# Hidden layers of the MLP moved to split float32r matmuls held in reused attention buffers, with a small reorder in the ScalarE attention phase

A Trainium2 kernel in raw Bass, reviewed for correctness before it was run.

## The reference

~~~python
import numpy as np
import jax
import jax.numpy as jnp
def _softmax(x, axis=-1):
    return jax.nn.softmax(x, axis=axis)
def _gelu(x):
    return jax.nn.gelu(x, approximate=True)
def _silu(x):
    return jax.nn.silu(x)
def _sigmoid(x):
    return jax.nn.sigmoid(x)
def _layernorm(x, axis=-1, eps=1e-05):
    m = jnp.mean(x, axis=axis, keepdims=True)
    v = jnp.var(x, axis=axis, keepdims=True)
    return (x - m) / jnp.sqrt(v + eps)
def _scatter_add(tgt, idx, src, axis=0):
    return tgt.at[idx].add(src)
def _segment_sum(src, seg, n):
    return jax.ops.segment_sum(src, seg, n)
kernel_name = 'mk_adj_ffn_d2_adj_r2_287ffd'
def setup_inputs(seed: int=0):
    np.random.seed(seed)
    _w = jnp.asarray
    def _rec_inputs():
        import jax
        import jax.numpy as jnp
        _gk = jax.random.key(seed)
        x = -0.0003929 + 0.9999 * jax.random.normal(jax.random.fold_in(_gk, 1), (32, 256, 256), jnp.float32)
        _w = (1.0 + jnp.arange(256, dtype=jnp.float32)) ** (-0.5)
        _w = _w / _w.mean()
        _pij = jnp.clip(0.0078125 * _w[:, None] * _w[None, :], 0.0, 1.0)
        _a = jax.random.uniform(jax.random.fold_in(_gk, 2), (256, 256)) < _pij
        _a = jnp.logical_or(_a, jnp.eye(256, dtype=bool))
        _af = _a.astype(jnp.float32)
        _af = _af * jax.random.uniform(jax.random.fold_in(_gk, 3), (256, 256), jnp.float32, 0.05, 1)
        adj = _af
        return (x, adj)
    x, adj = _rec_inputs()
    def _L0_gnn_setup():
        import jax, jax.numpy as jnp
        import numpy as np
        B, N, D, O = (8, 2048, 256, 256)
        key = jax.random.key(seed)
        k1, k2, k3, k4 = jax.random.split(key, 4)
        x = jax.random.normal(k1, (B, N, D), dtype=jnp.float32)
        adj = jax.random.uniform(k2, (N, N), dtype=jnp.float32)
        weight = jax.random.normal(k3, (D, O), dtype=jnp.float32) * 0.02
        bias = jax.random.normal(k4, (O,), dtype=jnp.float32) * 0.02
        return {'x': x, 'adj': adj, 'weight': weight, 'bias': bias}
    _L0_gnn_all = _L0_gnn_setup()
    _L0_gnn_in = {k: v for k, v in _L0_gnn_all.items() if k in ('weight', 'bias')}
    del _L0_gnn_all
    def _L0_ffn_setup():
        import jax, jax.numpy as jnp
        import numpy as np
        FP8_MAX = 448.0
        K, N = (256, 256)
        key = jax.random.key(seed)
        kx, kw = jax.random.split(key)
        x = jax.random.normal(kx, (8, 4096, K), dtype=jnp.float32)
        weight = jax.random.normal(kw, (K, N), dtype=jnp.float32) * 0.02
        return {'x': x, 'weight': weight}
    _L0_ffn_all = _L0_ffn_setup()
    _L0_ffn_in = {k: v for k, v in _L0_ffn_all.items() if k in ('weight',)}
    del _L0_ffn_all
    def _L1_gnn_setup():
        import jax, jax.numpy as jnp
        import numpy as np
        B, N, D = (8, 1024, 256)
        key = jax.random.key(seed)
        k1, k2, k3, k4, k5 = jax.random.split(key, 5)
        neuron_states = jax.random.normal(k1, (B, N, D), dtype=jnp.float32)
        adjacency = jax.random.randint(k2, (N, N), 0, 2).astype(jnp.float32)
        scale = 1.0 / np.sqrt(D)
        Wq = jax.random.normal(k3, (D, D), dtype=jnp.float32) * scale
        Wk = jax.random.normal(k4, (D, D), dtype=jnp.float32) * scale
        Wv = jax.random.normal(k5, (D, D), dtype=jnp.float32) * scale
        return {'neuron_states': neuron_states, 'adjacency': adjacency, 'Wq': Wq, 'Wk': Wk, 'Wv': Wv}
    _L1_gnn_all = _L1_gnn_setup()
    _L1_gnn_in = {k: v for k, v in _L1_gnn_all.items() if k in ('Wq', 'Wk', 'Wv')}
    del _L1_gnn_all
    def _L1_ffn_setup():
        import jax, jax.numpy as jnp
        import numpy as np
        MARK_AX = 0
        OP_MUL = 1
        OPCODE_BASE = 2
        ALU_LO, ALU_HI = (64, 80)
        AX_CARRY_LO, AX_CARRY_HI = (96, 112)
        OUTPUT_LO, OUTPUT_HI = (128, 144)
        NIB_A, NIB_B, RESULT, OP_START = (0, 1, 2, 3)
        GE_DIM = 160
        N_POS = 8
        N_LAYERS = 7
        OPCODE = 27
        def _decode_nibble(x16):
            return jnp.argmax(x16 > 0.5, axis=-1).astype(x16.dtype)
        key = jax.random.key(seed)
        k1, k2, k3 = jax.random.split(key, 3)
        x_bd = jax.random.uniform(k1, (4, 4096, 256), dtype=jnp.float32)
        W = jax.random.normal(k2, (N_LAYERS, GE_DIM, GE_DIM), dtype=jnp.float32) * 0.05
        b = jax.random.normal(k3, (N_LAYERS, GE_DIM), dtype=jnp.float32) * 0.01
        return {'x_bd': x_bd, 'W': W, 'b': b}
    _L1_ffn_all = _L1_ffn_setup()
    _L1_ffn_in = {k: v for k, v in _L1_ffn_all.items() if k in ('W', 'b')}
    del _L1_ffn_all
    return {'x': x, 'adj': adj, 'L0_gnn_weight': _L0_gnn_in['weight'], 'L0_gnn_bias': _L0_gnn_in['bias'], 'L0_ffn_weight': _L0_ffn_in['weight'], 'L1_gnn_Wq': _L1_gnn_in['Wq'], 'L1_gnn_Wk': _L1_gnn_in['Wk'], 'L1_gnn_Wv': _L1_gnn_in['Wv'], 'L1_ffn_W': _L1_ffn_in['W'], 'L1_ffn_b': _L1_ffn_in['b']}
def reference(x, adj, L0_gnn_weight, L0_gnn_bias, L0_ffn_weight, L1_gnn_Wq, L1_gnn_Wk, L1_gnn_Wv, L1_ffn_W, L1_ffn_b):
    import jax
    import jax.numpy as jnp
    def _L0_gnn_ref(x, adj, weight, bias):
        import jax, jax.numpy as jnp
        import numpy as np
        B, N, D, O = (8, 2048, 256, 256)
        y = jnp.einsum('nm,bmd->bnd', adj, x)
        out = jnp.einsum('bnd,do->bno', y, weight) + bias
        return out
    def _L0_ffn_ref(x, weight):
        import jax, jax.numpy as jnp
        import numpy as np
        FP8_MAX = 448.0
        K, N = (256, 256)
        B, S, _ = x.shape
        x2d = x.reshape(-1, K)
        x_amax = jnp.max(jnp.abs(x2d))
        x_scale = FP8_MAX / jnp.maximum(x_amax, 1e-12)
        x_fp8 = jnp.clip(x2d * x_scale, -FP8_MAX, FP8_MAX).astype(jnp.float8_e4m3fn)
        w_amax = jnp.max(jnp.abs(weight))
        w_scale = FP8_MAX / jnp.maximum(w_amax, 1e-12)
        w_fp8 = jnp.clip(weight.T * w_scale, -FP8_MAX, FP8_MAX).astype(jnp.float8_e4m3fn)
        res = jnp.matmul(x_fp8.astype(jnp.float32), w_fp8.astype(jnp.float32).T)
        out = res * (1.0 / x_scale * (1.0 / w_scale))
        return out.reshape(B, S, N).astype(x.dtype)
    def _L1_gnn_ref(neuron_states, adjacency, Wq, Wk, Wv):
        import jax, jax.numpy as jnp
        import numpy as np
        B, N, D = (8, 1024, 256)
        q = jnp.einsum('bnd,ed->bne', neuron_states, Wq)
        k = jnp.einsum('bnd,ed->bne', neuron_states, Wk)
        v = jnp.einsum('bnd,ed->bne', neuron_states, Wv)
        rel = jnp.einsum('bnd,bmd->bnm', q, k)
        rel = adjacency.T[None, :, :] * rel
        rel = rel / jnp.linalg.norm(rel, axis=2, keepdims=True)
        return jnp.einsum('bnm,bmd->bnd', rel, v)
    def _L1_ffn_ref(x_bd, W, b):
        import jax, jax.numpy as jnp
        import numpy as np
        MARK_AX = 0
        OP_MUL = 1
        OPCODE_BASE = 2
        ALU_LO, ALU_HI = (64, 80)
        AX_CARRY_LO, AX_CARRY_HI = (96, 112)
        OUTPUT_LO, OUTPUT_HI = (128, 144)
        NIB_A, NIB_B, RESULT, OP_START = (0, 1, 2, 3)
        GE_DIM = 160
        N_POS = 8
        N_LAYERS = 7
        OPCODE = 27
        def _decode_nibble(x16):
            return jnp.argmax(x16 > 0.5, axis=-1).astype(x16.dtype)
        B, S, D = x_bd.shape
        mask = (x_bd[..., MARK_AX] >= 0.5) & (x_bd[..., OP_MUL] >= 0.5)
        a_lo = _decode_nibble(x_bd[..., ALU_LO:ALU_LO + 16])
        a_hi = _decode_nibble(x_bd[..., ALU_HI:ALU_HI + 16])
        b_lo = _decode_nibble(x_bd[..., AX_CARRY_LO:AX_CARRY_LO + 16])
        b_hi = _decode_nibble(x_bd[..., AX_CARRY_HI:AX_CARRY_HI + 16])
        op_val = x_bd[..., OPCODE_BASE + OPCODE]
        x_ge = jnp.zeros((B, S, N_POS, GE_DIM), dtype=x_bd.dtype)
        x_ge = x_ge.at[..., 0, NIB_A].set(a_lo)
        x_ge = x_ge.at[..., 1, NIB_A].set(a_hi)
        x_ge = x_ge.at[..., 0, NIB_B].set(b_lo)
        x_ge = x_ge.at[..., 1, NIB_B].set(b_hi)
        x_ge = x_ge.at[..., :, OP_START + OPCODE].set(op_val[..., None])
        h = x_ge
        for i in range(N_LAYERS):
            h = jnp.einsum('bspd,ed->bspe', h, W[i]) + b[i]
            if i < N_LAYERS - 1:
                h = jax.nn.relu(h)
        res_lo = jnp.clip(jnp.round(h[..., 0, RESULT]), 0, 15).astype(jnp.int32)
        res_hi = jnp.clip(jnp.round(h[..., 1, RESULT]), 0, 15).astype(jnp.int32)
        m = mask[..., None].astype(x_bd.dtype)
        add_lo = 2.0 * jax.nn.one_hot(res_lo, 16, dtype=x_bd.dtype) * m
        add_hi = 2.0 * jax.nn.one_hot(res_hi, 16, dtype=x_bd.dtype) * m
        out = x_bd.at[..., OUTPUT_LO:OUTPUT_LO + 16].add(add_lo)
        out = out.at[..., OUTPUT_HI:OUTPUT_HI + 16].add(add_hi)
        return out
    x = x + _L0_gnn_ref(_layernorm(x, axis=-1), adj, L0_gnn_weight, L0_gnn_bias)
    x = x + _L0_ffn_ref(_layernorm(x, axis=-1), L0_ffn_weight)
    x = x + _L1_gnn_ref(_layernorm(x, axis=-1), adj, L1_gnn_Wq, L1_gnn_Wk, L1_gnn_Wv)
    x = x + _L1_ffn_ref(_layernorm(x, axis=-1), L1_ffn_W, L1_ffn_b)
    return x
_drawn_inputs = setup_inputs
def setup_inputs(seed=0):
    import zlib
    import numpy as np
    out = dict(_drawn_inputs(seed))
    spreads = {}
    factors = {}
    for name, (base, spread) in spreads.items():
        noise = np.random.default_rng([zlib.crc32(name.encode()), seed]).standard_normal(out[name].shape)
        drawn = base * np.exp(spread * noise) if base else spread * noise
        out[name] = jnp.asarray(drawn.astype(out[name].dtype))
    for name, factor in factors.items():
        out[name] = (out[name] * factor).astype(out[name].dtype)
    return out
~~~

## The kernel before

This version passed the check below.

Parts that the change does not touch are left out, as marked.

~~~python
from contextlib import ExitStack
import concourse.bass as bass
from concourse import mybir
from concourse.alu_op_type import AluOpType as ALU
ACT = mybir.ActivationFunctionType
AX = mybir.AxisListType
F32 = mybir.dt.float32
BF16 = mybir.dt.bfloat16
I32 = mybir.dt.int32
F32R = mybir.dt.float32r
PARTS = ("high", "low")
PRODUCTS = ((0, 0), (0, 1), (1, 0))
P = 128
EPS = 1e-5
FP8_MAX = 448.0
AMAX_FLOOR = 1e-12
MAGIC_SHIFT = float(1 << 20)
MIN_NORMAL = 2.0 ** -6
LEAST_MAGIC = 1.5 * MIN_NORMAL * MAGIC_SHIFT
EXPONENT_BITS = 0x7F800000
HALF_BIT = 0x00400000
SIGN_BIT = -(1 << 31)
INT_MAGIC = float(1 << 23)
MARK_COL, MUL_COL, OPCODE_COL = 0, 1, 29
NIBBLES_COL, NIBBLES = 64, 4
OUTPUT_COL, OUTPUT_W = 128, 32
NIB = 16
GE_A, GE_B, GE_OP, GE_RESULT = 0, 1, 30, 2
N_POS_USED = 2
# ... lines 30 to 39 left out
def adj_ffn_kernel(nc, x, adj, adj_turned, gnn_w, gnn_b, ffn_w, wq, wk, wv_turned, mlp, layers, ge, out):
    B, N, D = x.shape
    LAYERS, GE = layers, ge
    NT = N // P
    DT = D // P
    TILES = B * NT
    UB = 2
    UT = UB * NT
    UNITS = B // UB
    UW = UT * D
    BW = NT * D
    REM = GE - P
    CHUNKS = P // REM
    CW = 512
    SLOTS = CW * CHUNKS // N_POS_USED // P
    GROUP = 16
    GROUPS = TILES // GROUP
    SENT = 2
    HALF = SLOTS // 2
    BLOCKS = TILES // SLOTS
    HID = LAYERS - 2
    RELUS = LAYERS - 1
    NF = NIBBLES + 1
    x_rows = x.rearrange("b (h p) d -> p (b h) d", p=P)
    out_rows = out.rearrange("b (h p) d -> p (b h) d", p=P)
    with ExitStack() as ctx:
        def sb(name, shape, dt=F32):
            return ctx.enter_context(nc.sbuf_tensor(name, shape, dt))
        def sem(name):
            return ctx.enter_context(nc.semaphore(name))
        AHEAD = 3
# ... lines 71 to 130 left out
        psum = ctx.enter_context(nc.psum_tensor("psum", [P, 8, 512], F32))
# ... lines 132 to 152 left out
        sent = small[:, 7 * TILES:7 * TILES + SENT * GROUP].rearrange("p (s f) -> p s f", f=SENT)
        got_back = small[:, 7 * TILES + SENT * GROUP:7 * TILES + (SENT + 1) * GROUP]
        sel = [b[:].rearrange("p (s t) -> p s t", s=GROUP) for b in (buf_w, buf_m)]
        to_tile = [b[:].rearrange("p (s t) -> p s t", s=GROUP) for b in (buf_t, buf_n)]
        prod = buf_r[:]
        room = xn_all[:].rearrange("p t d -> p (t d)")
        taken = [0]
        def take(n):
            taken[0] += n
            return room[:, taken[0] - n:taken[0]]
        f_rows = take(SLOTS * P).rearrange("p (s f) -> p s f", f=P)
        f_t = take(2 * CW).rearrange("p (h c) -> p h c", h=2)
        hid = [take(CW) for _ in range(CHUNKS)]
        hid_r = [take(CW) for _ in range(2)]
        last_sb = take(CW)
        to_part = take(GROUP * P).rearrange("p (s q) -> p s q", s=GROUP)
        to_part_t = [take(GROUP * P // 2).bitcast(BF16).rearrange("p (s q) -> p s q", s=GROUP) for _ in range(2)]
        parcels = take(GROUP * SENT * TILES).rearrange("p (s f t) -> p s f t", s=GROUP, f=SENT)
        arrived = take(SENT * TILES).rearrange("p (f t) -> p f t", f=SENT)
        nibbles_i = take((NIBBLES + 1) * TILES).bitcast(I32).rearrange("p (f t) -> p f t", t=TILES)
        rows_f = take(NF * TILES).rearrange("p (f t) -> p f t", f=NF)
        results = take(TILES // 2).bitcast(BF16)
        digit_i = take(3 * TILES).bitcast(I32).rearrange("p (a t) -> p a t", a=3)
        digit = take(N_POS_USED * TILES).rearrange("p (t a) -> p t a", a=N_POS_USED)
        onehot = take(TILES * OUTPUT_W)
        def unit(buf, k):
            return buf[:, bass.ds(UT * k, UT), :] if not isinstance(k, int) else buf[:, UT * k:UT * (k + 1), :]
        def block_of(rows, j):
            return rows[:, :, bass.ds(SLOTS * j, SLOTS)] if not isinstance(j, int) else rows[:, :, SLOTS * j:SLOTS * (j + 1)]
        def half(buf, k, b):
            t = UT * k + NT * b
# ... lines 184 to 215 left out
        att_done, x3_added = sem("att_done"), sem("x3_added")
        hits_ready, codes_ready, base_ready = sem("hits_ready"), sem("codes_ready"), sem("base_ready")
        base_left, base_right, output_stored = sem("base_left"), sem("base_right"), sem("output_stored")
        mask_step, feats_step, slots_step = sem("mask_step"), sem("feats_step"), sem("slots_step")
        counted, most_ready, most_int, total_int = sem("counted"), sem("most_ready"), sem("most_int"), sem("total_int")
        sums_done, place_step, zeroed = sem("sums_done"), sem("place_step"), sem("zeroed")
        pick_step, onehots, parcels_ready = sem("pick_step"), sem("onehots"), sem("parcels_ready")
        parcels_sent, parcels_in, all_arrived = sem("parcels_sent"), sem("parcels_in"), sem("all_arrived")
        part_turned, part_moved, unpack_step = sem("part_turned"), sem("part_moved"), sem("unpack_step")
        f_ready, all_results, back_onehots = sem("f_ready"), sem("all_results"), sem("back_onehots")
        sent_back, back_step, digit_step = sem("sent_back"), sem("back_step"), sem("digit_step")
        f_turned, f_t_ready = sem("f_turned"), sem("f_t_ready")
        main_done = [sem(f"main{c}_done") for c in range(CHUNKS)]
        hid_ready = [sem(f"hid{c}_ready") for c in range(CHUNKS)]
        rem_done, hid_r_ready = sem("rem_done"), sem("hid_r_ready")
        last_done, last_ready, last_turned = sem("last_done"), sem("last_ready"), sem("last_turned")
        clip_step, all_back, final_step, final_ready = sem("clip_step"), sem("all_back"), sem("final_step"), sem("final_ready")
        def rows_of(w):
            return w.rearrange("(t p) d -> p t d", p=P)
        waited = {}
        def stand_alone(engine, name):
            if name not in waited:
                waited[name] = sem(f"waited_{name}")
            engine.sem_inc(waited[name], 1)
        Y, G = (1, 2), (3, 4)
        QT, QK, FFN, VB, REL, XT, ATT, SS = 0, (1, 2), (3, 4), (5, 6), (1, 2), (3, 4), (5, 6), 7
        PREP = 7
        MAIN, RB, LAST, FT = (1, 2, 3, 4), 5, 0, (6, 7)
        COUNTS, ARRIVE, TURN, BACK = 0, 5, (1, 2, 3, 4), (5, 6)
        block = ctx.enter_context(nc.Block())
        @block.sync
        def _(sp):
            for par in range(2):
                sp.dma_start(unit(x_all, par), unit(x_rows, par)).then_inc(x_loaded[par], 16)
            sp.dma_start(wv_raw.rearrange("p (e d) -> p e d", e=DT), rows_of(wv_turned)).then_inc(wv_loaded, 16)
            sp.dma_start(ffn_w_sb[:], rows_of(ffn_w)).then_inc(ffn_loaded, 16)
            for dst, src in ((wq_sb, wq), (wk_sb, wk), (adj_nat[:], adj)):
                sp.dma_start(dst, rows_of(src)).then_inc(att_loaded, 16)
            sp.dma_start(mlp_sb[:], mlp).then_inc(mlp_loaded, 16)
            with sp.Fori(1, UNITS // 2) as j:
                for par in range(2):
                    sp.wait_ge(x_loaded[par], 16 * j)
                    stand_alone(sp, "sp")
                    sp.dma_start(unit(x_all, 2 * j + par), unit(x_rows, 2 * j + par)).then_inc(x_loaded[par], 16)
            def store(k):
                sp.wait_ge(base_ready, k + 1)
# ... lines 262 to 280 left out
        def _(pool):
# ... lines 282 to 298 left out
            pool.iota(iota_up[:], [[1, NIB]], base=1, channel_multiplier=0,
                      allow_small_or_imprecise_dtypes=True).then_inc(consts_ready, 1)
            pool.wait_ge(gnn_loaded, 32)
            def add_bias(k):
                pool.wait_ge(ln_rows[0], k + 1)
                pool.tensor_tensor(unit(x_all, k), unit(x_all, k),
                                   bias_bc.unsqueeze(1).to_broadcast([P, UT, D]), ALU.add).then_inc(bias_added, 1)
            add_bias(0)
            pool.wait_ge(amax_parts, 1)
            pool.partition_all_reduce(amax[:, 1:2], amax_p[:, 1:2], P, bass.bass_isa.ReduceOp.max).then_inc(amax_ready, 1)
            with pool.Fori(1, UNITS) as k:
                add_bias(k)
            pool.wait_ge(amax_parts, 2)
            pool.partition_all_reduce(amax[:, 0:1], amax_p[:, 0:1], P, bass.bass_isa.ReduceOp.max).then_inc(amax_ready, 1)
            def scale_up(k):
                if after(k, 4):
# ... lines 315 to 319 left out
            def at_least_normal(k):
                pool.wait_ge(exponent_ready, k + 1)
                stand_alone(pool, "pool")
                pool.tensor_scalar(buf_m[:], buf_m[:], LEAST_MAGIC, None, ALU.max).then_inc(magic_ready, 1)
            def rounded(k):
                pool.wait_ge(summed_ready, k + 1)
                if after(k, 1):
                    pool.wait_ge(q_turned, k)
                pool.tensor_tensor(q_rows[:].rearrange("p t d -> p (t d)"), buf_t[:], buf_m[:],
                                   ALU.subtract).then_inc(q_ready, 1)
            def add_rows(k):
                pool.wait_ge(ln_rows[3], k + 1)
                pool.tensor_tensor(unit(x_all, k), unit(x_all, k), unit(xn_all, k), ALU.add).then_inc(base_ready, 1)
            def low_relations(k):
                for b in range(UB):
# ... lines 335 to 366 left out
        def _(act):
# ... lines 368 to 373 left out
            def spread(n, k):
                act.wait_ge(ln_moments[n], k + 1)
                stand_alone(act, "act")
                for i in range(UT):
                    ins = act.activation(xn_all[:, UT * k + i, :], x_all[:, UT * k + i, :], ACT.Square,
                                         bias=nmean[:, i:i + 1], accum_out=squares[:, i:i + 1])
                ins.then_inc(ln_squares[n], 1)
                act.wait_ge(ln_squares[n], k + 1)
                act.activation(std[:, n], squares[:], ACT.Sqrt, scale=1.0 / D, bias=eps[:, 0:1]).then_inc(ln_std[n], 1)
            def scale_rows(n, k):
                act.wait_ge(ln_shift[n], k + 1)
                stand_alone(act, "act")
                for i in range(UT):
                    ins = act.activation(xn_all[:, UT * k + i, :], x_all[:, UT * k + i, :], ACT.Identity,
                                         scale=rstd[:, n, i:i + 1], bias=shift[:, n, i:i + 1])
                ins.then_inc(ln_rows[n], 1)
            act.wait_ge(consts_ready, 1)
            root(0, 0)
            def move_y(k, par, b):
                act.wait_ge(y_done, UB * k + b + 1)
                act.copy(y_t[par][:, b].rearrange("p e n -> p (e n)"), psum[:, Y[b], :]).then_inc(y_moved, 1)
            def phase_a(k, par, final=None):
                nxt2 = final is None or final + 2 < UNITS
                nxt3 = final is None or final + 3 < UNITS
# ... lines 398 to 414 left out
            act.wait_ge(wv_loaded, 16)
            act.copy(wv_t[0][:].rearrange("p e d -> p (e d)"), wv_raw).then_inc(weights_high, 1)
            phase_a(0, 0)
            with act.Fori(0, UNITS // 2 - 2) as j:
# ... lines 419 to 422 left out
            act.wait_ge(prep_done, 1)
            act.copy(qk_w[0][:].rearrange("p e d -> p (e d)"), psum[:, PREP, :]).then_inc(weights_high, 1)
            def scale_up(k):
                if k:
# ... lines 427 to 429 left out
            def rows_b(k):
# ... lines 431 to 433 left out
                for i in range(UT):
                    ins = act.activation(xn_b[:, i, :], x_all[:, UT * k + i, :], ACT.Identity,
                                         scale=rstd[:, 2, i:i + 1], bias=shift[:, 2, i:i + 1])
                ins.then_inc(ln_rows[2], 1)
            def move_q(k):
                act.wait_ge(q_turned, k + 1)
                act.copy(q_t[:].rearrange("p b e n -> p (b e n)"), psum[:, QT, :].bitcast(BF16)).then_inc(q_t_ready, 1)
            def move_xt(k):
                for b in range(UB):
                    act.wait_ge(xt_turned, UB * k + b + 1)
                    act.copy(xn_t[0][:, :, b, :], psum[:, XT[b], :].rearrange("p (e n) -> p e n", e=DT)).then_inc(xt_moved, 1)
            def move_qk(k, e):
                act.wait_ge(qk_done, DT * k + e + 1)
                act.copy(qk_t[0][:, e].rearrange("p b n -> p (b n)"), psum[:, QK[e], :]).then_inc(qk_moved, 1)
            def move_v(k, b):
                act.wait_ge(v_done, UB * k + b + 1)
                act.copy(v_sb[0][:, b].rearrange("p m d -> p (m d)"), psum[:, VB[b], :]).then_inc(v_moved, 1)
            def high_relations(k):
                for b in range(UB):
                    act.wait_ge(rel_masked, UB * k + b + 1)
                    act.copy(rel_t[0][:, b], rel_32[:, b]).then_inc(rel_high, 1)
            def square_relations(k, scaled_later):
                if scaled_later:
# ... lines 457 to 462 left out
            act.wait_ge(scales_ready, 1)
            scale_up(0)
            scale_up(1)
            move_q(0)
            scale_up(2)
            root(2, 0)
            move_q(1)
            move_xt(0)
            root(2, 1)
            def phase_b(k, final=None):
                nxt = final is None or final + 1 < UNITS
                nxt2 = final is None or final + 2 < UNITS
                if nxt:
                    rows_b(k + 1)
                move_qk(k, 0)
                move_qk(k, 1)
                if nxt2:
                    move_q(k + 2)
                if after(k, 1):
                    spread(3, k - 1)
                move_v(k, 0)
                high_relations(k)
                move_v(k, 1)
                if nxt:
                    move_xt(k + 1)
                square_relations(k, final is None or final + AHEAD < UNITS)
                if after(k, 1):
                    scale_rows(3, k - 1)
                if nxt2:
                    root(2, k + 2)
                root_norm(k)
            phase_b(0)
            with act.Fori(1, UNITS - AHEAD) as k:
                phase_b(k)
            for k in range(UNITS - AHEAD, UNITS):
                phase_b(k, final=k)
            root(3, UNITS - 1)
            act.wait_ge(mlp_loaded, 16)
            def relu(dst, src, bias, s):
                act.activation(dst, src, ACT.Relu, bias=bias).then_inc(s, 1)
            def mlp_block(j):
                for h in range(2):
                    act.wait_ge(f_turned, 2 * j + h + 1)
                    act.copy(f_t[:, h, :], psum[:, FT[h], :]).then_inc(f_t_ready, 1)
                for l in range(RELUS):
                    act.wait_ge(rem_done, RELUS * j + l + 1)
                    relu(hid_r[l % 2], psum[:, RB, :], b_rem[:, l:l + 1], hid_r_ready)
                    for c in range(0, CHUNKS, 2):
                        act.wait_ge(main_done[c], RELUS * j + l + 1)
                        relu(hid[c], psum[:, MAIN[c], :], b_main[:, l:l + 1], hid_ready[c])
                act.wait_ge(last_done, j + 1)
                act.activation(last_sb, psum[:, LAST, :], ACT.Identity, bias=b_out[:, 0:1]).then_inc(last_ready, 1)
            def move_part(g, which):
                act.wait_ge(part_turned, g + 1)
                if after(g, 2):
                    act.wait_ge(sent_back, g)
                act.copy(to_part_t[which].rearrange("p s q -> p (s q)"),
                         psum[:, TURN[0]:TURN[-1] + 1, :].rearrange("p b c -> p (b c)")).then_inc(part_moved, 1)
            move_part(0, 0)
            mlp_block(0)
            act.wait_ge(total_int, 1)
            total = act.value_load(total_i[0:1, 0:1])
            with act.If(SLOTS * P < total):
                with act.Fori(1, BLOCKS) as j:
                    with act.If(SLOTS * P * j < total):
# ... lines 528 to 535 left out
        def _(pe):
            pe.wait_ge(adj_loaded, 16)
            pe.wait_ge(gnn_loaded, 32)
            def y_part(k, par):
                pe.wait_ge(ln_rows[0], k + 1)
                for b in range(UB):
# ... lines 542 to 548 left out
                    mm.then_inc(y_done, 1)
            def gnn_part(k, par):
                for b in range(UB):
                    pe.wait_ge(y_moved, UB * k + b + 1)
# ... lines 553 to 688 left out
            def mlp_block(j):
                pe.wait_ge(f_ready, j + 1)
                for h in range(2):
                    for s in range(HALF):
                        mm = pe.transpose(psum[:, FT[h], s * P:(s + 1) * P], f_rows[:, h * HALF + s, :], ident[:])
                    mm.then_inc(f_turned, 1)
                for c in range(CHUNKS):
                    if c % 2 == 0:
                        pe.wait_ge(f_t_ready, 2 * j + c // 2 + 1)
                    pe.matmul(psum[:, MAIN[c], :], w_in_m[:, c % 2, :], f_t[:, c // 2, :],
                              start=True, stop=True).then_inc(main_done[c], 1)
                for c in range(CHUNKS):
                    mm = pe.matmul(psum[REM * c:REM * (c + 1), RB, :], w_in_r[:, c % 2, :], f_t[:, c // 2, :],
                                   start=True, stop=True)
                mm.then_inc(rem_done, 1)
                for l in range(1, HID + 1):
                    done = RELUS * j + l
                    def from_main(c):
                        pe.wait_ge(hid_ready[c], done)
                        pe.matmul(psum[:, MAIN[c], :], w_mm[:, l - 1, :], hid[c], start=True, stop=False)
                    for c in range(CHUNKS - 1):
                        from_main(c)
                    pe.wait_ge(hid_r_ready, done)
                    pe.wait_ge(hid_ready[CHUNKS - 1], done)
                    for c in range(CHUNKS):
                        pe.matmul(psum[REM * c:REM * (c + 1), RB, :], w_mr[:, l - 1, :], hid[c],
                                  start=True, stop=False, skip_group_check=True)
                    pe.matmul(psum[:, RB, :], w_rr[:, l - 1, :], hid_r[(l - 1) % 2], start=False, stop=True,
                              skip_group_check=True).then_inc(rem_done, 1)
                    from_main(CHUNKS - 1)
                    for c in range(CHUNKS):
                        pe.matmul(psum[:, MAIN[c], :], w_rm[:, l - 1, c, :], hid_r[(l - 1) % 2],
                                  start=False, stop=True).then_inc(main_done[c], 1)
                for c in range(CHUNKS):
                    pe.wait_ge(hid_ready[c], RELUS * (j + 1))
                    pe.matmul(psum[REM * c:REM * (c + 1), LAST, :], w6_m[:], hid[c],
                              start=True, stop=False, skip_group_check=True)
                pe.wait_ge(hid_r_ready, RELUS * (j + 1))
                pe.matmul(psum[:, LAST, :], w6_r[:], hid_r[HID % 2], start=False, stop=True,
                          skip_group_check=True).then_inc(last_done, 1)
                pe.wait_ge(last_ready, j + 1)
                for s in range(HALF):
                    mm = pe.transpose(psum[:, FT[0], s * P:(s + 1) * P], last_sb[:, s * P:(s + 1) * P], ident[:])
                mm.then_inc(last_turned, 1)
            pe.wait_ge(counted, 1)
            counts = pos[:, TILES - 1:TILES]
            pe.matmul(psum[:, COUNTS, 0:1], before[:], counts, start=True, stop=True)
            pe.matmul(psum[0:TILES, COUNTS, 1:2], ones[:], counts, start=True, stop=True).then_inc(sums_done, 1)
            def send(g):
                pe.wait_ge(parcels_ready, g + 1)
# ... lines 739 to 785 left out
        def _(dve):
            def moments(n, k, nth=None):
                nth = k if nth is None else nth
                stand_alone(dve, "dve")
                for i in range(UT):
                    ins = dve.bn_stats(stats[:, i], tile_of(x_all, k, i))
                ins.then_inc(ln_stats[n], 1)
                dve.wait_ge(ln_stats[n], nth + 1)
                stand_alone(dve, "dve")
                for i in range(UT):
                    ins = dve.bn_aggr(mv[:, i], stats[:, i])
                ins.then_inc(ln_moments[n], 1)
            def tile_of(buf, k, i):
                return buf[:, UT * k + i, :]
            def normalise(n, k, dst):
                dve.wait_ge(ln_std[n], k + 1)
                dve.reciprocal(rstd[:, n], std[:, n]).then_inc(ln_rstd[n], 1)
                dve.wait_ge(ln_rstd[n], k + 1)
                for i in range(UT):
                    ins = dve.tensor_scalar(dst(i), tile_of(x_all, k, i), mv[:, i, 0:1], rstd[:, n, i:i + 1],
                                            ALU.subtract, ALU.mult)
                ins.then_inc(ln_rows[n], 1)
            def mean(n, k):
                dve.tensor_scalar(nmean[:], sums[:], -1.0 / D, None, ALU.mult).then_inc(ln_moments[n], 1)
            def scale_and_shift(n, k):
                dve.wait_ge(ln_std[n], k + 1)
                if after(k, 1):
                    dve.wait_ge(ln_rows[n], k)
                dve.reciprocal(rstd[:, n], std[:, n]).then_inc(ln_rstd[n], 1)
                dve.wait_ge(ln_rstd[n], k + 1)
                if n == 2:
                    dve.scalar_tensor_tensor(out=shift[:, n], in0=mv[:, :, 0], scalar=-1.0, in1=rstd[:, n],
                                             op0=ALU.mult, op1=ALU.mult).then_inc(ln_shift[n], 1)
                else:
                    dve.tensor_tensor(shift[:, n], nmean[:], rstd[:, n], ALU.mult).then_inc(ln_shift[n], 1)
            def low(dst, src, high, s):
                return dve.tensor_tensor(dst, src, high.bitcast(F32), ALU.subtract).then_inc(s, 1)
            def exponents(m, w):
                return dve.tensor_scalar(m.bitcast(I32), w.bitcast(I32), EXPONENT_BITS, HALF_BIT,
                                         ALU.bitwise_and, ALU.bitwise_or)
            def at_least(m):
                return dve.tensor_scalar(m, m, LEAST_MAGIC, None, ALU.max)
            def round_weight():
                dve.wait_ge(amax_ready, 1)
                dve.wait_ge(consts_ready, 3)
                dve.tensor_scalar(amax[:, 1:2], amax[:, 1:2], AMAX_FLOOR, None, ALU.max).then_inc(wq_step, 1)
                dve.wait_ge(wq_step, 1)
                dve.reciprocal(finv[:, 1:2], amax[:, 1:2]).then_inc(wq_step, 1)
                dve.wait_ge(wq_step, 2)
                dve.tensor_scalar(fscale[:, 1:2], finv[:, 1:2], FP8_MAX, None, ALU.mult).then_inc(wq_step, 1)
                dve.wait_ge(wq_step, 3)
                w_flat = ffn_w_sb[:].rearrange("p e d -> p (e d)")
# ... lines 838 to 844 left out
                dve.scalar_tensor_tensor(out=wc, in0=w_flat, scalar=fscale[:, 1:2], in1=wb,
                                         op0=ALU.mult, op1=ALU.add).then_inc(wq_step, 1)
                dve.wait_ge(wq_step, 7)
                dve.tensor_tensor(ffn_wq[:].rearrange("p e d -> p (e d)"), wc, wb, ALU.subtract).then_inc(ffn_wq_ready, 1)
            def first_norm(k, par, j):
                dve.wait_ge(x_loaded[par], 16 * (j + 1))
                moments(0, k)
            def first_rows(k, par):
                if after(k, 2):
                    dve.wait_ge(y_done, UB * (k - 1))
                normalise(0, k, lambda i: xn_a[par][:, i, :])
            def add_gnn(k):
                dve.wait_ge(bias_added, k + 1)
                for b in range(UB):
                    dve.wait_ge(gnn_done, UB * k + b + 1)
                    for h in range(NT):
                        i = b * NT + h
                        ins = dve.scalar_tensor_tensor(
                            out=tile_of(x_all, k, i), in0=psum[:, G[b], h * D:(h + 1) * D], scalar=1.0,
                            in1=tile_of(x_all, k, i), op0=ALU.mult, op1=ALU.add, accum_out=sums[:, i:i + 1])
                    ins.then_inc(x1_added, 1)
                dve.wait_ge(x1_added, UB * (k + 1))
            def see_amax(k):
                dve.wait_ge(ln_rows[1], k + 1)
                dve.tensor_reduce(column(amax_u, k), unit(xn_all, k).rearrange("p t d -> p (t d)"), AX.X, ALU.max,
                                  apply_absolute_value=True).then_inc(amax_seen, 1)
            def phase_a(k, par, j3, final=None):
                nxt3 = final is None or final + 3 < UNITS
                add_gnn(k)
# ... lines 874 to 887 left out
            for k in range(3):
                first_norm(k, k % 2, k // 2)
                first_rows(k, k % 2)
                if k == 1:
                    dve.wait_ge(ffn_loaded, 16)
                    dve.tensor_reduce(amax_p[:, 1:2], ffn_w_sb[:].rearrange("p e d -> p (e d)"), AX.X, ALU.max,
                                      apply_absolute_value=True).then_inc(amax_parts, 1)
            dve.wait_ge(weights_high, 1)
            low(wv_t[1][:].rearrange("p e d -> p (e d)"), wv_raw, wv_t[0][:].rearrange("p e d -> p (e d)"), weights_low)
# ... lines 897 to 903 left out
            dve.wait_ge(amax_seen, UNITS)
            dve.tensor_reduce(amax_p[:, 0:1], amax_u[:], AX.X, ALU.max).then_inc(amax_parts, 1)
            dve.wait_ge(amax_ready, 2)
            dve.tensor_scalar(amax[:, 0:1], amax[:, 0:1], AMAX_FLOOR, None, ALU.max).then_inc(scale_step, 1)
            dve.wait_ge(scale_step, 1)
            dve.reciprocal(finv[:, 0:1], amax[:, 0:1]).then_inc(scale_step, 1)
# ... lines 910 to 921 left out
            def add_magic(k):
                dve.wait_ge(magic_ready, k + 1)
                dve.scalar_tensor_tensor(out=buf_t[:], in0=unit(xn_all, k).rearrange("p t d -> p (t d)"),
                                         scalar=fscale[:, 0:1], in1=buf_m[:],
                                         op0=ALU.mult, op1=ALU.add).then_inc(summed_ready, 1)
            for k in range(AHEAD - 1):
                take_exponents(k)
# ... lines 929 to 1047 left out
            dve.wait_ge(mask_step, 2)
            dve.tensor_tensor_scan(pos, ones[:], mask[:, 1], 0.0, ALU.mult, ALU.add).then_inc(counted, 1)
            dve.wait_ge(counted, 1)
            dve.tensor_tensor(slot_of, pos, mask[:, 1], ALU.mult).then_inc(slots_step, 1)
            dve.wait_ge(codes_ready, UNITS)
            by_tile = feats[:, 0:NIBBLES, :].rearrange("p f t -> p t f")
            dve.tensor_scalar(by_tile, code, -1.0, float(NIB), ALU.mult, ALU.add).then_inc(feats_step, 1)
            dve.wait_ge(feats_step, 1)
            dve.scalar_tensor_tensor(out=by_tile, in0=code, scalar=0.0, in1=by_tile,
# ... lines 1057 to 1061 left out
            dve.wait_ge(feats_step, 4)
            dve.tensor_reduce(sent_of[:, 0, :], by_tile, AX.X, ALU.add).then_inc(feats_step, 1)
            dve.wait_ge(sums_done, 1)
            dve.tensor_copy(total_i[:], psum[0:1, COUNTS, 1:2]).then_inc(total_int, 1)
            dve.tensor_copy(packed[:, 0:1], psum[:, COUNTS, 0:1]).then_inc(place_step, 1)
            dve.tensor_scalar(used, iota_slot, pos[:, TILES - 1:TILES], None, ALU.is_le).then_inc(place_step, 1)
            dve.wait_ge(place_step, 1)
            dve.tensor_scalar(place_i[:, 0], iota_slot, packed[:, 0:1], -1.0, ALU.add, ALU.add).then_inc(place_step, 1)
            dve.wait_ge(place_step, 3)
            dve.tensor_scalar(place_i[:, 1], place_i[:, 0], P.bit_length() - 1, None,
# ... lines 1072 to 1074 left out
            dve.wait_ge(place_step, 5)
            dve.tensor_scalar(place, place_i, 1.0, None, ALU.add).then_inc(place_step, 1)
            dve.wait_ge(place_step, 6)
            dve.tensor_tensor(place[:, 0], place[:, 0], used, ALU.mult).then_inc(place_step, 1)
# ... lines 1079 to 1086 left out
            def send(g, which):
# ... lines 1088 to 1096 left out
                dve.wait_ge(pick_step, 3 * g + 2)
                dve.tensor_reduce(sent, parcels, AX.X, ALU.add).then_inc(pick_step, 1)
                if after(g, 1):
                    dve.wait_ge(part_turned, 1)
# ... lines 1101 to 1106 left out
            def take_in(g):
                dve.wait_ge(parcels_sent, g + 1)
                came = psum[:, ARRIVE, 0:SENT * TILES].rearrange("p (f t) -> p f t", f=SENT)
                if after(g, 1):
                    dve.wait_ge(parcels_in, g)
                    dve.tensor_tensor(arrived, came, arrived, ALU.add).then_inc(parcels_in, 1)
                else:
                    dve.tensor_copy(arrived, came).then_inc(parcels_in, 1)
# ... lines 1115 to 1123 left out
                        send(g, 1)
                        take_in(g)
            dve.drain().then_inc(all_arrived, 1)
            dve.wait_ge(all_arrived, 1)
            dve.tensor_copy(nibbles_i[:, NIBBLES], arrived[:, 0]).then_inc(unpack_step, 1)
            dve.wait_ge(unpack_step, 1)
            for f in range(NIBBLES):
                dve.tensor_scalar(nibbles_i[:, f], nibbles_i[:, NIBBLES], (NIB.bit_length() - 1) * f, NIB - 1,
                                  ALU.logical_shift_right, ALU.bitwise_and).then_inc(unpack_step, 1)
            dve.tensor_copy(rows_f[:, NIBBLES], arrived[:, 1]).then_inc(unpack_step, 1)
            dve.wait_ge(unpack_step, 1 + NIBBLES)
            dve.tensor_copy(rows_f[:, 0:NIBBLES], nibbles_i[:, 0:NIBBLES]).then_inc(unpack_step, 1)
            dve.wait_ge(unpack_step, 3 + NIBBLES)
            dve.wait_ge(zeroed, 1)
            dve.wait_ge(mlp_loaded, 16)
            def mlp_block(j):
                if after(j, 1):
                    dve.wait_ge(f_turned, 2 * j)
                dve.tensor_copy(f_rows[:, :, 0:NF], block_of(rows_f, j).rearrange("p f s -> p s f")).then_inc(f_ready, 1)
                for l in range(RELUS):
                    for c in range(1, CHUNKS, 2):
                        dve.wait_ge(main_done[c], RELUS * j + l + 1)
                        dve.tensor_scalar(hid[c], psum[:, MAIN[c], :], b_main[:, l:l + 1], 0.0,
                                          ALU.add, ALU.max).then_inc(hid_ready[c], 1)
                dve.wait_ge(last_turned, j + 1)
                got = psum[:, FT[0], :].rearrange("p (s c r) -> p s c r", c=CHUNKS, r=REM)[:, :, :, 0]
                into = found[:].rearrange("p a (h s) -> p s h a", h=2)
                for a in range(N_POS_USED):
                    ins = dve.tensor_scalar(into[:, :, :, a], got[:, :, a:CHUNKS:N_POS_USED], 0.0, float(NIB - 1), ALU.max, ALU.min)
                ins.then_inc(clip_step, 1)
                dve.wait_ge(clip_step, 4 * j + 1)
                dve.tensor_scalar(found[:], found[:], INT_MAGIC, INT_MAGIC, ALU.add, ALU.subtract).then_inc(clip_step, 1)
                dve.wait_ge(clip_step, 4 * j + 2)
                dve.scalar_tensor_tensor(out=packed[:], in0=found[:, 1], scalar=float(NIB), in1=found[:, 0],
                                         op0=ALU.mult, op1=ALU.add).then_inc(clip_step, 1)
                dve.wait_ge(clip_step, 4 * j + 3)
                into = results[:, bass.ds(SLOTS * j, SLOTS)] if not isinstance(j, int) else results[:, 0:SLOTS]
                dve.tensor_scalar(into, packed[:], 1.0, None, ALU.add).then_inc(clip_step, 1)
            mlp_block(0)
            dve.wait_ge(total_int, 1)
# ... lines 1164 to 1169 left out
            def take_back(g, which):
# ... lines 1171 to 1182 left out
                dve.wait_ge(back_step, 5 * g + 1)
                dve.tensor_reduce(got_back.unsqueeze(2), prod_s, AX.X, ALU.add).then_inc(back_step, 1)
                dve.wait_ge(back_step, 5 * g + 2)
                prod_t = prod.rearrange("p (t s) -> p t s", s=GROUP)
                dve.tensor_tensor(prod_t, sel[which].rearrange("p s t -> p t s"),
                                  got_back.unsqueeze(1).to_broadcast([P, TILES, GROUP]), ALU.mult).then_inc(back_step, 1)
                dve.wait_ge(back_step, 5 * g + 3)
                dve.tensor_reduce(back_sum.unsqueeze(2), prod_t, AX.X, ALU.add).then_inc(back_step, 1)
                dve.wait_ge(back_step, 5 * g + 4)
                dve.tensor_tensor(result, result, back_sum, ALU.add).then_inc(back_step, 1)
            take_back(0, 0)
            with dve.If(GROUP < longest):
# ... lines 1195 to 1198 left out
            dve.wait_ge(all_back, 1)
            dve.tensor_scalar(digit_i[:, 2], result, -1.0, None, ALU.add).then_inc(digit_step, 1)
            dve.wait_ge(digit_step, 1)
            dve.tensor_scalar(digit_i[:, 0], digit_i[:, 2], SIGN_BIT | (NIB - 1), None, ALU.bitwise_and).then_inc(digit_step, 1)
# ... lines 1203 to 1205 left out
            dve.tensor_scalar(digit, digit_i[:, 0:N_POS_USED].rearrange("p a t -> p t a"), 1.0, None,
                              ALU.add).then_inc(digit_step, 1)
            dve.wait_ge(digit_step, 4)
            dve.wait_ge(base_ready, UNITS)
# ... lines 1210 to 1215 left out
            dve.scalar_tensor_tensor(out=cols, in0=onehot.rearrange("p (t c) -> p t c", t=TILES), scalar=2.0, in1=cols,
                                     op0=ALU.mult, op1=ALU.add).then_inc(final_ready, 1)
def lay_out_mlp(w, b):
    import numpy as np
# ... lines 1220 to 1247 left out
def kernel(x, adj, L0_gnn_weight, L0_gnn_bias, L0_ffn_weight, L1_gnn_Wq, L1_gnn_Wk, L1_gnn_Wv, L1_ffn_W, L1_ffn_b):
# ... lines 1249 to 1260 left out
    args = [nc.dram_tensor(name, a.shape, mybir.dt.from_np(a.dtype), kind="ExternalInput").ap()
            for name, a in laid.items()]
    out = nc.dram_tensor("out", x.shape, F32, kind="ExternalOutput").ap()
# ... lines 1264 to 1266 left out
~~~

## The change

The main-part products of the MLP's five hidden layers stop using full fp32 matmuls. Each weight and activation is split into a float32r high part and a float32r remainder, and three products are summed in PSUM. The parts live in attention buffers that are idle by then (`xn_t`, `qk_t`, `rel_t`, `v_sb`, `qk_w`, `wv_t`), so no SBUF is added. ScalarE makes the high parts, VectorE makes the low parts, and layer weights are double-buffered. In `phase_b`, ScalarE also moves the next quantised rows between the two query/key moves.

~~~diff
--- before.py
+++ after.py
@@ -164,8 +164,14 @@
         f_t = take(2 * CW).rearrange("p (h c) -> p h c", h=2)
         hid = [take(CW) for _ in range(CHUNKS)]
         hid_r = [take(CW) for _ in range(2)]
         last_sb = take(CW)
+        hid_parts = [[(xn_t, qk_t)[c // 2][part][:, c % 2].rearrange("p b n -> p (b n)") for part in (0, 1)]
+                     for c in range(CHUNKS)]
+        hid_r_parts = [[rel_t[part][:, par].rearrange("p m n -> p (m n)") for part in (0, 1)] for par in (0, 1)]
+        mm_parts = [[v_sb[part][:, par, 0, 0:P] for part in (0, 1)] for par in (0, 1)]
+        rm_parts = [[w[part][:].rearrange("p e d -> p (e d)").rearrange("p (c e) -> p c e", c=CHUNKS) for part in (0, 1)]
+                    for w in (qk_w, wv_t)]
         to_part = take(GROUP * P).rearrange("p (s q) -> p s q", s=GROUP)
         to_part_t = [take(GROUP * P // 2).bitcast(BF16).rearrange("p (s q) -> p s q", s=GROUP) for _ in range(2)]
         parcels = take(GROUP * SENT * TILES).rearrange("p (s f t) -> p s f t", s=GROUP, f=SENT)
         arrived = take(SENT * TILES).rearrange("p (f t) -> p f t", f=SENT)
@@ -227,8 +233,12 @@
         f_turned, f_t_ready = sem("f_turned"), sem("f_t_ready")
         main_done = [sem(f"main{c}_done") for c in range(CHUNKS)]
         hid_ready = [sem(f"hid{c}_ready") for c in range(CHUNKS)]
         rem_done, hid_r_ready = sem("rem_done"), sem("hid_r_ready")
+        hid_high = [sem(f"hid{c}_high") for c in range(CHUNKS)]
+        hid_low = [sem(f"hid{c}_low") for c in range(CHUNKS)]
+        hid_r_high, hid_r_low = sem("hid_r_high"), sem("hid_r_low")
+        layer_high, layer_low = sem("layer_high"), sem("layer_low")
         last_done, last_ready, last_turned = sem("last_done"), sem("last_ready"), sem("last_turned")
         clip_step, all_back, final_step, final_ready = sem("clip_step"), sem("all_back"), sem("final_step"), sem("final_ready")
         def rows_of(w):
             return w.rearrange("(t p) d -> p t d", p=P)
@@ -474,11 +484,11 @@
                 nxt2 = final is None or final + 2 < UNITS
                 if nxt:
                     rows_b(k + 1)
                 move_qk(k, 0)
-                move_qk(k, 1)
                 if nxt2:
                     move_q(k + 2)
+                move_qk(k, 1)
                 if after(k, 1):
                     spread(3, k - 1)
                 move_v(k, 0)
                 high_relations(k)
@@ -499,18 +509,34 @@
             root(3, UNITS - 1)
             act.wait_ge(mlp_loaded, 16)
             def relu(dst, src, bias, s):
                 act.activation(dst, src, ACT.Relu, bias=bias).then_inc(s, 1)
+            def high_layer(l):
+                act.copy(mm_parts[l % 2][0], w_mm[:, l, :])
+                act.copy(rm_parts[l % 2][0], w_rm[:, l]).then_inc(layer_high, 1)
             def mlp_block(j):
+                for l in (0, 1):
+                    high_layer(l)
                 for h in range(2):
                     act.wait_ge(f_turned, 2 * j + h + 1)
                     act.copy(f_t[:, h, :], psum[:, FT[h], :]).then_inc(f_t_ready, 1)
                 for l in range(RELUS):
                     act.wait_ge(rem_done, RELUS * j + l + 1)
                     relu(hid_r[l % 2], psum[:, RB, :], b_rem[:, l:l + 1], hid_r_ready)
-                    for c in range(0, CHUNKS, 2):
+                    if l < HID:
+                        act.wait_ge(hid_r_ready, RELUS * j + l + 1)
+                        act.copy(hid_r_parts[l % 2][0], hid_r[l % 2]).then_inc(hid_r_high, 1)
+                    for c in range(CHUNKS):
                         act.wait_ge(main_done[c], RELUS * j + l + 1)
-                        relu(hid[c], psum[:, MAIN[c], :], b_main[:, l:l + 1], hid_ready[c])
+                        if c % 2 == 0:
+                            relu(hid[c], psum[:, MAIN[c], :], b_main[:, l:l + 1], hid_ready[c])
+                            if l < HID:
+                                act.wait_ge(hid_ready[c], RELUS * j + l + 1)
+                                act.copy(hid_parts[c][0], hid[c]).then_inc(hid_high[c], 1)
+                        elif l < HID:
+                            relu(hid_parts[c][0], psum[:, MAIN[c], :], b_main[:, l:l + 1], hid_high[c])
+                    if 1 <= l < HID - 1:
+                        high_layer(l + 1)
                 act.wait_ge(last_done, j + 1)
                 act.activation(last_sb, psum[:, LAST, :], ACT.Identity, bias=b_out[:, 0:1]).then_inc(last_ready, 1)
             def move_part(g, which):
                 act.wait_ge(part_turned, g + 1)
@@ -702,11 +728,20 @@
                                    start=True, stop=True)
                 mm.then_inc(rem_done, 1)
                 for l in range(1, HID + 1):
                     done = RELUS * j + l
+                    split = HID * j + l
                     def from_main(c):
-                        pe.wait_ge(hid_ready[c], done)
-                        pe.matmul(psum[:, MAIN[c], :], w_mm[:, l - 1, :], hid[c], start=True, stop=False)
+                        for i, (w, x) in enumerate(((0, 0), (1, 0), (0, 1))):
+                            if i == 0:
+                                pe.wait_ge(hid_ready[c], done)
+                                pe.wait_ge(hid_high[c], split)
+                            elif x == 1:
+                                pe.wait_ge(hid_low[c], split)
+                            pe.matmul(psum[:, MAIN[c], :], mm_parts[(l - 1) % 2][w], hid_parts[c][x],
+                                      start=i == 0, stop=False)
+                    pe.wait_ge(layer_high, split)
+                    pe.wait_ge(layer_low, split)
                     for c in range(CHUNKS - 1):
                         from_main(c)
                     pe.wait_ge(hid_r_ready, done)
                     pe.wait_ge(hid_ready[CHUNKS - 1], done)
@@ -715,11 +750,14 @@
                                   start=True, stop=False, skip_group_check=True)
                     pe.matmul(psum[:, RB, :], w_rr[:, l - 1, :], hid_r[(l - 1) % 2], start=False, stop=True,
                               skip_group_check=True).then_inc(rem_done, 1)
                     from_main(CHUNKS - 1)
+                    pe.wait_ge(hid_r_low, split)
                     for c in range(CHUNKS):
-                        pe.matmul(psum[:, MAIN[c], :], w_rm[:, l - 1, c, :], hid_r[(l - 1) % 2],
-                                  start=False, stop=True).then_inc(main_done[c], 1)
+                        for i, (w, x) in enumerate(PRODUCTS):
+                            mm = pe.matmul(psum[:, MAIN[c], :], rm_parts[(l - 1) % 2][w][:, c, :],
+                                           hid_r_parts[(l - 1) % 2][x], start=False, stop=i == len(PRODUCTS) - 1)
+                        mm.then_inc(main_done[c], 1)
                 for c in range(CHUNKS):
                     pe.wait_ge(hid_ready[c], RELUS * (j + 1))
                     pe.matmul(psum[REM * c:REM * (c + 1), LAST, :], w6_m[:], hid[c],
                               start=True, stop=False, skip_group_check=True)
@@ -817,10 +855,12 @@
                     dve.scalar_tensor_tensor(out=shift[:, n], in0=mv[:, :, 0], scalar=-1.0, in1=rstd[:, n],
                                              op0=ALU.mult, op1=ALU.mult).then_inc(ln_shift[n], 1)
                 else:
                     dve.tensor_tensor(shift[:, n], nmean[:], rstd[:, n], ALU.mult).then_inc(ln_shift[n], 1)
-            def low(dst, src, high, s):
-                return dve.tensor_tensor(dst, src, high.bitcast(F32), ALU.subtract).then_inc(s, 1)
+            def low(dst, src, high, s=None):
+                ins = dve.tensor_tensor(dst, src, high.bitcast(F32), ALU.subtract)
+                if s is not None:
+                    ins.then_inc(s, 1)
             def exponents(m, w):
                 return dve.tensor_scalar(m.bitcast(I32), w.bitcast(I32), EXPONENT_BITS, HALF_BIT,
                                          ALU.bitwise_and, ALU.bitwise_or)
             def at_least(m):
@@ -1135,17 +1175,33 @@
             dve.tensor_copy(rows_f[:, 0:NIBBLES], nibbles_i[:, 0:NIBBLES]).then_inc(unpack_step, 1)
             dve.wait_ge(unpack_step, 3 + NIBBLES)
             dve.wait_ge(zeroed, 1)
             dve.wait_ge(mlp_loaded, 16)
+            def low_layer(l, nth):
+                dve.wait_ge(layer_high, nth)
+                low(mm_parts[l % 2][1], w_mm[:, l, :], mm_parts[l % 2][0])
+                low(rm_parts[l % 2][1], w_rm[:, l], rm_parts[l % 2][0], layer_low)
             def mlp_block(j):
                 if after(j, 1):
                     dve.wait_ge(f_turned, 2 * j)
                 dve.tensor_copy(f_rows[:, :, 0:NF], block_of(rows_f, j).rearrange("p f s -> p s f")).then_inc(f_ready, 1)
+                for l in (0, 1):
+                    low_layer(l, HID * j + l + 1)
                 for l in range(RELUS):
-                    for c in range(1, CHUNKS, 2):
-                        dve.wait_ge(main_done[c], RELUS * j + l + 1)
-                        dve.tensor_scalar(hid[c], psum[:, MAIN[c], :], b_main[:, l:l + 1], 0.0,
-                                          ALU.add, ALU.max).then_inc(hid_ready[c], 1)
+                    if l < HID:
+                        dve.wait_ge(hid_r_high, HID * j + l + 1)
+                        low(hid_r_parts[l % 2][1], hid_r[l % 2], hid_r_parts[l % 2][0], hid_r_low)
+                    for c in range(CHUNKS):
+                        if c % 2:
+                            dve.wait_ge(main_done[c], RELUS * j + l + 1)
+                            dve.tensor_scalar(hid[c], psum[:, MAIN[c], :], b_main[:, l:l + 1], 0.0,
+                                              ALU.add, ALU.max).then_inc(hid_ready[c], 1)
+                        if l < HID:
+                            dve.wait_ge(hid_ready[c], RELUS * j + l + 1)
+                            dve.wait_ge(hid_high[c], HID * j + l + 1)
+                            low(hid_parts[c][1], hid[c], hid_parts[c][0], hid_low[c])
+                    if 1 <= l < HID - 1:
+                        low_layer(l + 1, HID * j + l + 2)
                 dve.wait_ge(last_turned, j + 1)
                 got = psum[:, FT[0], :].rearrange("p (s c r) -> p s c r", c=CHUNKS, r=REM)[:, :, :, 0]
                 into = found[:].rearrange("p a (h s) -> p s h a", h=2)
                 for a in range(N_POS_USED):
~~~

## The check

The check is the build for the chip, then a run in the instruction-level simulator with its race detector on. The run must end, and the outputs must be finite and agree with the reference within bounds. The ways it can end:

A. it passes
B. a data race: two accesses to the same memory (SBUF, PSUM or DRAM) that nothing orders, a PSUM bank conflict among them
C. a semaphore race: a wait that different increments can meet, or an increment or clear that is not ordered with a wait and can change what the wait sees
D. deadlock or hang: instructions wait on each other for ever, whether the build finds the cycle, the simulator stops, or the run times out
E. NaN or inf turns up in an output or on the way
F. wrong values: finite, but they differ from the reference by more than the check allows
G. a read of memory that was never written or still holds another tile's data, or an access out of bounds
H. the build refuses the kernel: no space, an operand or instruction that the hardware rules do not allow, or a check of the builder such as low-precision accumulation
I. the chip stops the program with an error

## The review, before the run

Sizes: REM=32, CHUNKS=4, CW=512, HID=5, RELUS=6, BLOCKS=8.

**Least trusted: odd chunks in PSUM.** For c=1 and c=3 with l<5, ScalarE runs `relu(hid_parts[c][0], psum[:, MAIN[c], :], ...)`. VectorE runs `dve.tensor_scalar(hid[c], psum[:, MAIN[c], :], ...)`. Both wait only for `main_done[c]`, so nothing orders these two reads of one bank.
- They are two reads, so no byte is raced.
- The Trainium skill's PSUM page says a ScalarE read and a VectorE read of one bank and quadrant also collide on silicon. A detector that applies this to reads would report it.
- In time they tend to follow each other. VectorE first runs `low` for the previous even chunk, which waits for `hid_high[c-1]`. ScalarE begins its odd relu at that same point.
- The next write is safe: `from_main` waits for both `hid_ready[c]` and `hid_high[c]`.

**Second doubt: the reorder in `phase_b`.** `move_q(k + 2)` now precedes `move_qk(k, 1)`. This hangs if the chain to `q_turned` for k+2 passes a wait on `qk_moved` for (k, 1), through `add_magic` on VectorE or the transposes on TensorE. Those loops are not shown. Pool's `rounded` must already precede `low_relations(k)`, because the old order needed that too.

**Counts.**
- `layer_high`: two up front, then l=1,2,3, so 5 per block. TensorE's `split = HID*j + l` runs from 5j+1 to 5j+5, and `low_layer` uses the same numbers.
- `hid_high[c]`, `hid_low[c]`, `hid_r_high` and `hid_r_low`: one for each l=0..4, so 5 per block. This matches `HID*j + l + 1` on VectorE and `split` on TensorE.
- `hid_ready[c]`, `hid_r_ready` and `main_done[c]`: still 6 per block. Each `hid_ready[c]` has one producing engine.

**Reuse in flight.**
- Weight slots: `high_layer(l + 1)` overwrites the slot of weight l-1. ScalarE has by then waited for all four `main_done[c]` at 6j+l+1, which follow that weight's last matmul. VectorE's low write follows `layer_high`.
- Across blocks, slot 0 held weight 4. ScalarE waits for `last_done` before the next `high_layer(0)`.
- `hid_parts[c]`: rewritten after `main_done[c]` of the layer that read it. VectorE's read of the high part is ordered through `hid_low[c]`, which TensorE waits for.
- `hid[c]`: TensorE's remaining reads, into RB and LAST, precede the next `main_done` in its queue.
- `hid_r` and `hid_r_parts`: two slots. Rewriting at l needs layer l's `rem_done`, which follows layer l-1's `hid_r_low` wait and its matmuls.
- Attention data: `move_part(0, 0)` waits for `part_turned` before ScalarE's first new write. TensorE raises it after all attention matmuls, and those waited for the low parts.

**Same-engine hazards.** ScalarE waits for `hid_ready[c]` or `hid_r_ready` before its copies. VectorE waits for `hid_ready[c]` before `low`. The first copy in `high_layer` and the first `low` in `low_layer` have no increment, but a later instruction on the same engine carries one, as elsewhere in the kernel.

**Deadlock in the MLP.** Layers 1 and 2 use weights 0 and 1, made before the loop. Weight l+1 is made after trip l and first needed by layer l+2. VectorE at l waits on ScalarE at l, ScalarE on TensorE layer l, and TensorE on both at l-1. There is no cycle.

**Shapes and dtypes.** `xn_t[part][:, e]`, `qk_t[part][:, e]` and `rel_t[part][:, b]` flatten to 512 columns. `qk_w` and `wv_t` regroup as 4×128, matching `w_rm[:, l]`. `v_sb[part][:, par, 0, 0:P]` is 128 wide. High and low parts are written through the float32r tensors the attention phase already multiplies. Everything read is written first.

**PSUM groups.** Only the first product in `from_main` has `start=True`. The remainder products accumulate and stop on the third, one bank per chunk.

**Numerics.** Only the low×low term is dropped. Odd chunks compute relu on two engines, but `low` subtracts the actual high part, so any difference is absorbed. The result is rounded to a digit and is mostly small, so tiny errors rarely matter.

**Resources.** Twelve semaphores are added, and the kernel's total is not fully visible. No SBUF is added.

The unordered pair is reads only, and every write is ordered by a quoted wait.

Chances: A 0.53, B 0.27, C 0.01, D 0.10, E 0.01, F 0.03, G 0.01, H 0.03, I 0.01.

Forecast: A

## The result

The version failed with a data race.

~~~text
PsumBankConflict: PSUM bank conflict (core 0): DVE READ(psum) and the earlier Activation READ(psum) both use PSUM bank 2, partitions 0-31, and nothing orders them: the earlier instruction is Activation instruction #608 and engine DVE is only synchronized with Activation instructions through #607. Two engines may not access one 2048-byte PSUM bank within the same 32-partition quadrant at the same time, reads included and whether or not their bytes overlap (here partitions 0-127 on Activation and 0-127 on DVE): the bank is one single-ported RAM per partition and the hardware does not arbitrate. On trn2 the NEFF runs to completion and NRT reports TRAINIUM_NC_ERROR_TYPE_PSUM_COLLISION (NRT_EXEC_COMPLETED_WITH_ERR, code 1004), a colliding read can return corrupted data and a colliding Activation or DVE write is mostly dropped; measured for every pairing of a PE write, an Activation read or write and a DVE read or write in one block, clean across quadrants and across banks. Order the two with a semaphore wait, or put them on different banks. (neuron-cc's scheduler fences such pairs, in a pass concourse does not run; Tile serializes the accesses to each PSUM bank.)
Prior Instruction I-885 : ACT Activation wait:S[main1_done]>=1 out=[dt.float32r@xn_t_high_set+512:[[1024, 128], [1, 512]]] in=[dt.float32@psum_set+1024:[[4096, 128], [1, 512]], dt.float32@mlp_sb_set+4480:[[4495, 128], [1, 1]], 1, 0] func=ActivationFunctionType.Relu  update:S[hid1_high]++1
Current Instruction I-3801 : DVE TensorScalarPtr wait:S[main1_done]>=1 out=[dt.float32@xn_all_set+2560:[[16384, 128], [1, 512]]] in=[dt.float32@psum_set+1024:[[4096, 128], [1, 512]], dt.float32@mlp_sb_set+4480:[[4495, 128], [1, 1]], 0] op0=AluOpType.add reverse0=False op1=AluOpType.max reverse1=False apply_transpose=False is_tensor_scalar_addr=False is_scalar_tensor_tensor=False is_tensor_tensor_scan=False negate_second_output=False  update:S[hid1_ready]++1
~~~

## The repair

A later version passed the same check. Against the failing version:

~~~diff
--- before.py
+++ after.py
@@ -520,26 +520,24 @@
                     act.wait_ge(f_turned, 2 * j + h + 1)
                     act.copy(f_t[:, h, :], psum[:, FT[h], :]).then_inc(f_t_ready, 1)
                 for l in range(RELUS):
                     act.wait_ge(rem_done, RELUS * j + l + 1)
                     relu(hid_r[l % 2], psum[:, RB, :], b_rem[:, l:l + 1], hid_r_ready)
                     if l < HID:
                         act.wait_ge(hid_r_ready, RELUS * j + l + 1)
                         act.copy(hid_r_parts[l % 2][0], hid_r[l % 2]).then_inc(hid_r_high, 1)
                     for c in range(CHUNKS):
-                        act.wait_ge(main_done[c], RELUS * j + l + 1)
                         if c % 2 == 0:
+                            act.wait_ge(main_done[c], RELUS * j + l + 1)
                             relu(hid[c], psum[:, MAIN[c], :], b_main[:, l:l + 1], hid_ready[c])
-                            if l < HID:
-                                act.wait_ge(hid_ready[c], RELUS * j + l + 1)
-                                act.copy(hid_parts[c][0], hid[c]).then_inc(hid_high[c], 1)
-                        elif l < HID:
-                            relu(hid_parts[c][0], psum[:, MAIN[c], :], b_main[:, l:l + 1], hid_high[c])
+                        if l < HID:
+                            act.wait_ge(hid_ready[c], RELUS * j + l + 1)
+                            act.copy(hid_parts[c][0], hid[c]).then_inc(hid_high[c], 1)
                     if 1 <= l < HID - 1:
                         high_layer(l + 1)
                 act.wait_ge(last_done, j + 1)
                 act.activation(last_sb, psum[:, LAST, :], ACT.Identity, bias=b_out[:, 0:1]).then_inc(last_ready, 1)
             def move_part(g, which):
                 act.wait_ge(part_turned, g + 1)
                 if after(g, 2):
                     act.wait_ge(sent_back, g)
                 act.copy(to_part_t[which].rearrange("p s q -> p (s q)"),
~~~

## Why

The change gives the odd chunks two readers of one PSUM bank on two engines and puts no order between them.

Before the change each `MAIN` bank had one reader. ScalarE ran `for c in range(0, CHUNKS, 2)` and VectorE ran `for c in range(1, CHUNKS, 2)`. After it, ScalarE's loop covers all four chunks. For odd `c` with `l < HID` it runs `relu(hid_parts[c][0], psum[:, MAIN[c], :], b_main[:, l:l + 1], hid_high[c])`. VectorE still runs `dve.tensor_scalar(hid[c], psum[:, MAIN[c], :], ...)`. Each side waits for `main_done[c]` at `RELUS * j + l + 1`. Both waits are met by the same TensorE increment, so they order each reader after the matmul and not against the other reader.

The message can be placed exactly. `MAIN` is `(1, 2, 3, 4)`, so chunk 1 lives in bank 2, and both operands start at `psum_set+1024`, which is 2 × 512 fp32. The wait value is 1, so 6j + l + 1 = 1. That is block 0, layer 0, the first time the pair occurs. Both reads cover 512 columns on partitions 0-127, the whole bank in all four quadrants.

The words "only synchronized with Activation instructions through #607" fit the code. On ScalarE, the copy that raises `hid_high[0]` stands directly before the odd relu, which is #608. VectorE waits for `hid_high[0]` before `low(hid_parts[0][1], ...)` and then goes on to chunk 1. It therefore knows of everything up to that copy and nothing after it. That #607 is this copy is read from code order; the tool does not name it.

VectorE does wait for `hid_high[1]`, which the ScalarE relu raises, but only after its own PSUM read, before the `low` of chunk 1. TensorE's waits for `hid_ready[c]` and `hid_high[c]` protect the next write of the bank. They do nothing between the two reads.

The repair removes ScalarE's PSUM read of the odd banks. The `elif l < HID: relu(hid_parts[c][0], psum[...])` branch goes. The wait for `hid_ready[c]` and `act.copy(hid_parts[c][0], hid[c])` now serve every chunk. For odd `c`, `hid_ready[c]` is VectorE's increment, so ScalarE copies from SBUF after VectorE has read the bank and written `hid[c]`. Each `MAIN` bank again has one reader. This is a cure: the conflicting access no longer exists.

Moving `act.wait_ge(main_done[c], ...)` into the even branch is tidying, not the cure. Dropping that wait for odd `c` loses nothing where ScalarE goes on to write. `hid_ready[c]` reaches 6j + l + 1 only after VectorE has waited for `main_done[c]`, so rewriting `hid_parts[c][0]` and calling `high_layer(l + 1)` are still ordered after the matmuls. No cycle appears. On VectorE the odd `tensor_scalar` comes before its wait for `hid_high[c]`, so ScalarE's wait for `hid_ready[c]` can be met.

The rest of the change is unrelated to the fault: the reordered `move_q` and `move_qk`, the split weights, the reused attention buffers and the twelve semaphores. All of it stands unchanged in the version that passed.

A smaller edit would also order the pair: ScalarE waits for `hid_ready[c]` before the odd relu and still reads PSUM. Not run. The evidence does not settle whether the two reads overlapped in simulated time, since the tool reports missing order. Chunk 3 and the later trips with `l < HID` have the same code, but no report for them is shown.

## On a chip

Yes, whenever the two reads overlap in time: the Trainium skill's PSUM page reports that a ScalarE read and a VectorE read of one bank and quadrant raise `PSUM_COLLISION` and mostly return wrong data to the readers, while the run completes with status 1004. Here both reads span the whole bank on all 128 partitions, so an overlap could put wrong values into `hid[c]` and its high part. How often they would overlap is not shown.

## The review in hindsight

The review found the cause. It put this pair first, quoted both instructions, said that both "wait only for `main_done[c]`", and recalled that two such reads collide on silicon. It then chose A and gave B 0.27.

The step that went wrong is resting the forecast on "They are two reads, so no byte is raced", repeated at the end as "The unordered pair is reads only, and every write is ordered by a quoted wait." The statement is true of bytes, but choosing A on it takes the detector to need a write, although the review had said that one applying the rule to reads would report the pair. The check's own list of failures counts a PSUM bank conflict as a data race, and the PSUM page includes reads against reads. Having established that nothing orders the pair, the review had what it needed for B.

"In time they tend to follow each other" does not help either. It describes likely timing, not order. It also rests on `low` lasting at least as long as the relu, because the same bullet has ScalarE's relu starting when VectorE starts `low` for the even chunk. Following VectorE's waits up to its odd `tensor_scalar` shows the last ScalarE signal seen is `hid_high[c-1]`, one instruction short of the relu. The tool printed the same gap, #607 against #608.

The other closings hold as far as the passing repair shows: the reorder in `phase_b`, the counts, the buffer reuse and the resources all survived unchanged.

## What to carry to other kernels

When a change makes a second engine read a matmul result, list the readers of each PSUM bank by engine and find a wait between every two on different engines, even if all are reads. Two waits on the same producer's semaphore order both readers after the producer and by themselves leave them unordered against each other. Letting one engine evacuate the bank and the other read its SBUF copy, behind the semaphore of that evacuation, removes the conflict between the two readers; the next write of the bank still needs its own wait.
